# A change to a kernel

A Trainium2 kernel in raw Bass. Each change is traced through the code before it is run; then its result is given, and at the end why.

## The inputs

From the reference program:

~~~python
kernel_name = 'mk_seq_postln_d1_jaxref_r4_0ffbc5'
_drawn_inputs = setup_inputs
def setup_inputs(seed: int=0):
    np.random.seed(seed)
    _w = jnp.asarray
    def _L0_attn_setup():
        import math
        import jax, jax.numpy as jnp
        import numpy as np
        NUM_HEAD = 16
        EMB = 512
        HEAD_DIM = EMB // NUM_HEAD
        B, T = (2, 512)
        def get_slopes(n):
            start = 2 ** (-2 ** (-(math.log2(n) - 3)))
            return np.array([start * start ** i for i in range(n)], dtype=np.float32)
        key = jax.random.key(seed)
        ks = jax.random.split(key, 5)
        x = jax.random.normal(ks[0], (B, T, EMB), jnp.float32)
        def w(k, scale=0.02):
            return jax.random.normal(k, (EMB, EMB), jnp.float32) * scale
        return {'x': x, 'Wq': w(ks[1]), 'bq': jnp.zeros((EMB,), jnp.float32), 'Wk': w(ks[2]), 'bk': jnp.zeros((EMB,), jnp.float32), 'Wv': w(ks[3]), 'bv': jnp.zeros((EMB,), jnp.float32), 'Wo': w(ks[4], scale=0.02 / math.sqrt(24)), 'bo': jnp.zeros((EMB,), jnp.float32)}
    _L0_attn_in = _L0_attn_setup()
    def _L0_ffn_setup():
        import jax, jax.numpy as jnp
        import numpy as np
        D_MODEL = 512
        D_FF = 2048
        N_EXPERTS = 4
        B, S = (2, 512)
        key = jax.random.key(seed)
        ks = jax.random.split(key, 6)
        scale = 0.02
        return {'hidden_states': jax.random.normal(ks[0], (B, S, D_MODEL), dtype=jnp.float32), 'Wr': jax.random.normal(ks[1], (D_MODEL, N_EXPERTS), dtype=jnp.float32) * scale, 'br': jnp.zeros((N_EXPERTS,), dtype=jnp.float32), 'Wg': jax.random.normal(ks[2], (N_EXPERTS, D_MODEL, D_FF), dtype=jnp.float32) * scale, 'Wu': jax.random.normal(ks[3], (N_EXPERTS, D_MODEL, D_FF), dtype=jnp.float32) * scale, 'Wd': jax.random.normal(ks[4], (N_EXPERTS, D_FF, D_MODEL), dtype=jnp.float32) * scale}
    _L0_ffn_in = _L0_ffn_setup()
    _d = {'L0_attn_x': _L0_attn_in['x'], 'L0_attn_Wq': _L0_attn_in['Wq'], 'L0_attn_bq': _L0_attn_in['bq'], 'L0_attn_Wk': _L0_attn_in['Wk'], 'L0_attn_bk': _L0_attn_in['bk'], 'L0_attn_Wv': _L0_attn_in['Wv'], 'L0_attn_bv': _L0_attn_in['bv'], 'L0_attn_Wo': _L0_attn_in['Wo'], 'L0_attn_bo': _L0_attn_in['bo'], 'L0_ffn_Wr': _L0_ffn_in['Wr'], 'L0_ffn_br': _L0_ffn_in['br'], 'L0_ffn_Wg': _L0_ffn_in['Wg'], 'L0_ffn_Wu': _L0_ffn_in['Wu'], 'L0_ffn_Wd': _L0_ffn_in['Wd']}
    _x0 = _d['L0_attn_x']
    _d['L0_attn_x'] = jax.random.normal(jax.random.fold_in(jax.random.key(seed), 1), (4, 512, 512), dtype=_x0.dtype)
    del _x0
    return _d
def setup_inputs(seed=0):
    import zlib
    import numpy as np
    out = dict(_drawn_inputs(seed))
    spreads = {'L0_attn_bq': (0.0, 0.8),
     'L0_attn_bk': (0.0, 0.8),
     'L0_attn_bv': (0.0, 0.8),
     'L0_attn_bo': (0.0, 0.1),
     'L0_ffn_br': (0.0, 0.394)}
    factors = {'L0_attn_Wq': 8.0, 'L0_attn_Wk': 8.0, 'L0_attn_Wv': 4.601, 'L0_attn_Wo': 3.733}
    for name, (base, spread) in spreads.items():
        noise = np.random.default_rng([zlib.crc32(name.encode()), seed]).standard_normal(out[name].shape)
        drawn = base * np.exp(spread * noise) if base else spread * noise
        out[name] = jnp.asarray(drawn.astype(out[name].dtype))
    for name, factor in factors.items():
        out[name] = (out[name] * factor).astype(out[name].dtype)
    return out
~~~

## The kernel

This version passes the check below. Parts that the changes do not touch are left out, as marked.

~~~python
import math
from collections import deque
from contextlib import ExitStack
import numpy as np
import concourse.bass as bass
from concourse import mybir
F32 = mybir.dt.float32
F32R = mybir.dt.float32r
I32 = mybir.dt.int32
U32 = mybir.dt.uint32
ALU = mybir.AluOpType
ACT = mybir.ActivationFunctionType
AX_X = mybir.AxisListType.X
P = 128
NB, SEQ, D = 4, 512, 512
NH = 16
HD = D // NH
GH = P // HD
KT = D // P
QT = SEQ // P
NG = NB * (NH // GH)
GPB = NH // GH
NT = NB * QT
NE, FF = 4, 2048
NS = NT + NE - 1
# ... lines 26 to 34 stand in the diff
C_LANE = C_FIRST + SW + 1
N_SMALL = C_LANE + P
WK, WQ, WV, WO = range(4)
FIRST = {WK: P, WQ: P, WV: 2 * P, WO: D}
UNIT_TILES = ((3,), (0, 1), (2,))
UNITS = [(g, h, tiles) for g in range(NG) for h in range(GH) for tiles in UNIT_TILES]
U = len(UNITS)
PER_HEAD = len(UNIT_TILES)
PER_GROUP = GH * PER_HEAD
T0 = NT - QT
LAST = NB - 1
DONE = (GPB - 1) * GH
# ... lines 47 to 52 left out
R_ROWS = R_LANE + QT + 1
# ... lines 54 to 60 left out
    at = 0
# ... lines 62 to 64 left out
def slopes():
    start = 2 ** (-2 ** (-(math.log2(NH) - 3)))
    return [float(np.float32(start * start ** i)) for i in range(NH)]
def cost_of(job):
    kind, t = job[0], job[1]
    return {"xT": [53] * 4, "K": [213] * 12, "Q": [213] * 12, "V": [107] * 24, "bv_wo": [213] * 12,
            "OT": [53] * (3 if t // QT == LAST else 4), "OP": [213] * (9 if t // QT == LAST else 12),
            "x1t": [53] * 4, "logit": [107] * 8, "OT_last": [53] * 4, "OP_rest": [213] * 3}[kind]
class Plan:
    def __init__(self):
        self.number, self.bank, self.before, self.act_number = {}, {}, {}, {}
# ... lines 76 to 81 left out
    def add(self, job, banks):
        n = len(self.number)
        self.number[job] = n + 1
        bank = n % banks
        self.bank[job] = bank
        self.before[job] = self.used.get(bank)
# ... lines 88 to 90 left out
def row_jobs(b, n):
    kinds = ((0, "OT"), (1, "OP"), (3, "logit"), (2, "x1t"))
    return [(kind, b * QT + n - lag) for lag, kind in kinds if 0 <= n - lag < QT]
def make_plan():
    plan = Plan()
    first = [("xT", 0, k) for k in range(KT)] + [("K", 0), ("Q", 0), ("V", 0, 0), ("V", 0, 1)]
    for job in first:
        plan.add(job, 2)
# ... lines 99 to 197 left out
    for job in list(queue):
        plan.add(job, 6)
# ... lines 200 to 203 left out
    for job in plan.tail:
        plan.add(job, 6)
    return plan
def build(nc, x, Wq, bq, Wk, bk, Wv, bv, Wo, bo, Wr, br, Wg, Wu, Wd,
# ... lines 208 to 213 left out
    with ExitStack() as ctx:
        ctx.enter_context(nc.allow_non_contiguous_dma(reason="small vectors laid across partitions"))
        def semaphore(name):
            return ctx.enter_context(nc.semaphore(name))
        banks = [ctx.enter_context(nc.psum_tensor(f"bank{i}", [P, 512], F32)) for i in range(8)]
        side_banks = banks[6:8] + banks[0:4]
# ... lines 220 to 222 left out
            def put(self, name, shape, dtype):
                t = nc.alloc_sbuf_tensor_at(name, shape, dtype, offset=self.at)
                self.at += (4 * int(np.prod(shape[1:])) + 31) // 32 * 32
                return t
        keep = Map(nc._sbuf_addr_for_side("left"))
        ident = keep.put("ident", [P, P], F32)
# ... lines 229 to 240 left out
        top = nc._sbuf_addr_for_side("right") // 32 * 32 - 4 * 2 * QT * D
        x_tok = Map(top).put("x_tok", [P, 2, QT, D], F32)
        raw_at = top + 4 * QT * D
# ... lines 244 to 246 left out
        p1 = Map(keep.at)
# ... lines 248 to 252 left out
        dist = p1.put("dist", [P, SEQ], F32)
        late = Map(p1.at)
        lane_hot = late.put("lane_hot", [P, NT, P], F32R)
        inside = late.put("inside", [P, NT, SW + 1], F32)
        placed = late.put("placed", [P, NT, 3, SW], F32R)
        xT_hi = p1.put("xT_hi", [P, KT, SEQ], F32R)
        xT_lo = p1.put("xT_lo", [P, KT, SEQ], F32R)
        qk_hi = p1.put("qk_hi", [P, 2, SEQ], F32R)
# ... lines 261 to 281 stand in the diff
        early = Map(p1.at)
        w_raw = early.put("w_raw", [P, 4, KT, D], F32)
        qscale = early.put("qscale", [P, D], F32)
        before = early.put("before", [P, P], F32)
        ones = early.put("ones", [P, P], F32)
        o_tok = p1.put("o_tok", [P, 2, QT, D], F32)
# ... lines 288 to 308 left out
        s_ident = semaphore("identity_loaded")
# ... lines 310 to 312 left out
        s_set = semaphore("constants_set")
# ... lines 314 to 316 left out
        s_whi, s_wlo = semaphore("w_hi_done"), semaphore("w_lo_done")
        s_wo_hi, s_wo = semaphore("wo_hi_done"), semaphore("wo_split")
        s_bv_hi, s_bv = semaphore("bv_hi_done"), semaphore("bv_split")
        s_xbo = semaphore("bias_added_to_x")
# ... lines 321 to 327 stand in the diff
        s_logit0 = semaphore("logit_half_added")
        s_st, s_mv, s_ln = semaphore("stats_done"), semaphore("moments_done"), semaphore("row_normalised")
        s_var, s_rstd = semaphore("variance_guarded"), semaphore("rstd_done")
        s_route = semaphore("routing_step")
# ... lines 332 to 346 left out
        def done(*job):
            return plan.number[job]
        W_ORDER = [(WK, 0), (WQ, 0), (WV, 0), (WK, 1), (WQ, 1), (WV, 1)]
        w_count = {w: n + 1 for n, w in enumerate(W_ORDER)}
        xT_count = {b: done("xT", b, KT - 1) for b in range(NB)}
        kqv_done = max(done("K", NG - 1), done("Q", NG - 1), done("V", NG // 2 - 1, 1))
# ... lines 353 to 356 left out
        def scores_count(g, h):
            return (g * GH + h + 1) * PER_HEAD
# ... lines 359 to 362 left out
        def residual(t):
            b, i = divmod(t, QT)
# ... lines 365 to 369 left out
        def o_heads(t):
            b = t // QT
            return b * NH + (DONE if b == LAST else NH)
# ... lines 373 to 379 left out
        number, found = banks[2][:, 0:NS], route[:, POS, :, :].rearrange("p t e -> p (t e)")[:, 0:NS]
        def sync(sp):
# ... lines 382 to 388 left out
            def load_stacks(g, h):
                sp.wait_ge(s_side_dve, max(done("K", g), done("Q", g)))
                if g:
                    sp.wait_ge(s_scores, scores_count(g - 1, h))
                rows = slice(h * HD, (h + 1) * HD)
                for stack, n, parts in ((k_stack, WK, (qk_hi, qk_hi, qk_lo)), (q_stack, WQ, (qk_hi, qk_lo, qk_hi))):
# ... lines 395 to 419 left out
            sp.dma_start(ident[:, :], c_ident).then_inc(s_ident, 16)
# ... lines 421 to 441 left out
            for u in range(U + 3):
                if x_due <= NB and plan.flushed.get(("OP", (x_due - 2) * QT + QT - 1), U + 9) <= u:
                    sp.wait_ge(s_side_dve, done("OP", (x_due - 2) * QT + QT - 1))
# ... lines 445 to 475 left out
        def tensor(pe):
            def products(bank_ap, st_hi, st_lo, mv_hi, mv_lo, tiles, i0, i1):
                steps = [(a, b, k) for k in tiles for a, b in ((st_hi, mv_hi), (st_lo, mv_hi), (st_hi, mv_lo))]
                for i in range(i0, min(i1, len(steps))):
                    a, b, k = steps[i]
                    mm = pe.matmul(bank_ap, a(k), b(k), start=(i == 0), stop=(i == len(steps) - 1))
                return mm
            def side(job, i0, i1):
# ... lines 484 to 493 left out
                if kind == "xT":
                    k = job[2]
                    if i0 == 0:
                        pe.wait_ge(s_ident, 16)
                        pe.wait_ge(s_x[t % 2], x_count(t))
                    for j in range(i0, i1):
                        mm = pe.transpose(bank[:, j * P:(j + 1) * P], x_tok[:, (t + 1) % 2, j, k * P:(k + 1) * P], ident[:, :])
                elif kind in ("K", "Q"):
                    n, m = {"K": WK, "Q": WQ}[kind], t % GPB
                    cols = slice(m * P, (m + 1) * P)
                    if i0 == 0:
                        pe.wait_ge(s_whi, w_count[n, part_of(n, m)])
                        pe.wait_ge(s_wlo, w_count[n, part_of(n, m)])
                        pe.wait_ge(s_side_dve, xT_count[t // GPB])
                    mm = products(bank[:, :], lambda k: w_hi[n][:, k, cols], lambda k: w_lo[n][:, k, cols],
                                  lambda k: xT_hi[:, k, :], lambda k: xT_lo[:, k, :], range(KT), i0, i1)
                elif kind == "V":
                    half = job[2]
                    heads = slice(t * 2 * P % D, t * 2 * P % D + 2 * P)
                    if i0 == 0:
                        w = w_count[WV, 0 if heads.stop <= FIRST[WV] else 1]
                        pe.wait_ge(s_whi, w)
                        pe.wait_ge(s_wlo, w)
                        pe.wait_ge(s_side_dve, xT_count[t * 2 // GPB])
                    for n in range(2):
                        j = slice((2 * half + n) * P, (2 * half + n + 1) * P)
                        a, b = max(i0 - 12 * n, 0), min(i1 - 12 * n, 12)
                        if a < b:
                            mm = products(bank[:, n * 2 * P:(n + 1) * 2 * P],
                                          lambda k: xT_hi[:, k, j], lambda k: xT_lo[:, k, j],
                                          lambda k: w_hi[WV][:, k, heads], lambda k: w_lo[WV][:, k, heads], range(KT), a, b)
                elif kind == "bv_wo":
                    if i0 == 0:
                        pe.wait_ge(s_bv, 1)
                        pe.wait_ge(s_wo, 1)
                    mm = products(bank[:, :], lambda k: oT_hi[:, 0, k, :], lambda k: oT_lo[:, 0, k, :],
                                  lambda k: w_hi[WO][:, k, :], lambda k: w_lo[WO][:, k, :], range(KT), i0, i1)
                elif kind == "OT":
                    b, i = divmod(t, QT)
                    if i0 == 0:
                        pe.wait_ge(s_o, o_heads(t))
                    for k in range(i0, i1):
                        mm = pe.transpose(bank[:, k * P:(k + 1) * P], o_tok[:, b % 2, i, k * P:(k + 1) * P], ident[:, :])
                elif kind == "OT_last":
                    pe.wait_ge(s_o, NB * NH)
                    for i in range(QT):
                        mm = pe.transpose(bank[:, i * P:(i + 1) * P], o_tok[:, LAST % 2, i, (KT - 1) * P:], ident[:, :])
                elif kind == "OP":
                    if i0 == 0:
                        pe.wait_ge(s_side_dve, done("OT", t))
                        pe.wait_ge(s_wo, 1)
                    mm = products(bank[:, :], lambda k: oT_hi[:, t % 2, k, :], lambda k: oT_lo[:, t % 2, k, :],
                                  lambda k: w_hi[WO][:, k, :], lambda k: w_lo[WO][:, k, :],
                                  range(KT if t < T0 else KT - 1), i0, i1)
                elif kind == "OP_rest":
                    pe.wait_ge(s_side_dve, done("OT_last", 0))
                    mm = products(bank[:, :], lambda k: oT_hi[:, 0, t % QT, :], lambda k: oT_lo[:, 0, t % QT, :],
                                  lambda k: w_hi[WO][:, k, :], lambda k: w_lo[WO][:, k, :], [KT - 1], i0, i1)
                elif kind == "x1t":
                    if i0 == 0:
                        pe.wait_ge(s_ln, t + 1)
                    for k in range(i0, i1):
                        mm = pe.transpose(bank[:, k * P:(k + 1) * P], x1_row(t)[:, k * P:(k + 1) * P], ident[:, :])
                else:
                    w2 = wr_split[:, :, :, :].rearrange("p k s e -> p k (s e)")
                    if i0 == 0:
                        pe.wait_ge(s_side_dve, done("x1t", t))
                        pe.wait_ge(s_wr, 1)
                    for q in range(i0, i1):
                        k, st = q // 2, (x1T_hi, x1T_lo)[q % 2]
                        mm = pe.matmul(bank[:, 0:2 * NE], st[:, t % 2, k, :], w2[:, k, :], start=(q == 0), stop=(q == 2 * KT - 1))
                if i1 == len(cost_of(job)):
                    mm.then_inc(s_side, 1)
            def unit_scores(u):
                g, h, tiles = UNITS[u]
                bank = banks[u % 2]
                if u % PER_HEAD == 0:
# ... lines 571 to 573 left out
                for i, at, width in spans(tiles):
                    mm = pe.matmul(bank[:, at:at + width], q_stack[:, h, i * P:(i + 1) * P], k_stack[:, h, 0:width],
                                   start=True, stop=True)
                mm.then_inc(s_scores, 1)
            def unit_transpose(u):
                blocks = sum(i + 1 for i in UNITS[u][2])
                bank = banks[2 + u % 2]
                pe.wait_ge(s_exp, u + 1)
                if u >= 2:
                    pe.wait_ge(s_pTlo, u - 1)
                for j in range(blocks):
                    mm = pe.transpose(bank[:, j * P:(j + 1) * P], probs[:, u % 2, j * P:(j + 1) * P], ident[:, :])
                mm.then_inc(s_pT, 1)
            def unit_values(u):
                g, h, tiles = UNITS[u]
                hd = g * GH + h
                bank = banks[4 + hd % 2]
# ... lines 591 to 602 stand in the diff
            def head_values(hd):
# ... lines 604 to 611 stand in the diff
            for u in range(U + 3):
                if u < U:
                    unit_scores(u)
                if 2 <= u < U + 2:
                    unit_transpose(u - 2)
# ... lines 617 to 619 left out
                if u >= 3:
                    unit_values(u - 3)
                    if u >= 4 + PER_HEAD and (u - 4) % PER_HEAD == 0:
                        head_values((u - 4) // PER_HEAD - 1)
# ... lines 624 to 626 left out
            head_values(NB * NH - 1)
# ... lines 628 to 631 left out
            pe.matmul(banks[1][:, 0:NT * NE], ones_r[:, :], hot_pad[:, NT - 1:, :].rearrange("p t e -> p (t e)"),
                      start=True, stop=True).then_inc(s_counts, 1)
            for n in range(NT):
                mm = pe.matmul(banks[0][:, 0:NT * NE], (ones_r if n else before_r)[:, :],
                               hot_pad[:, NT - 1 - n:2 * NT - 1 - n, :].rearrange("p t e -> p (t e)"),
                               start=(n == 0), stop=(n == NT - 1))
            mm.then_inc(s_rank, 1)
            pe.wait_ge(s_placed, 3)
            for t in range(NT):
                if t % NB == 0:
                    pe.wait_ge(s_route, R_LANE + t // NB + 1)
                mm = pe.matmul(banks[2][:, 0:3 * SW], lane_hot[:, t, :], placed[:, t, :, :].rearrange("p k s -> p (k s)"),
                               start=(t == 0), stop=(t == NT - 1))
            mm.then_inc(s_listed, 1)
            registers = {}
            def split_rows(s):
                bank = banks[4 + s % 3]
# ... lines 649 to 651 left out
                for k in range(KT):
                    mm = pe.transpose(bank[:, k * P:(k + 1) * P], y[:, s, k * P:(k + 1) * P], ident[:, :])
                mm.then_inc(s_xsT, 1)
            def up_pair(c, pr):
                idx = c * NPAIR + pr
                bank = banks[U_BANKS[idx % 3]]
# ... lines 658 to 667 left out
                for n, s in enumerate(PAIRS[pr]):
# ... lines 669 to 676 left out
                    for q, (a, w, k) in enumerate(seq):
                        mm = pe.matmul(bank[:, n * 2 * P:(n + 1) * 2 * P], a[:, s, k, :],
                                       up_w[w][k][:, :, :].rearrange("p a f -> p (a f)")[:, bass.ds(at, 2 * P)],
                                       start=(q == 0), stop=(q == len(seq) - 1))
                mm.then_inc(s_up, 1)
            def transpose_pair(c, pr):
# ... lines 683 to 687 left out
                for n in range(len(PAIRS[pr])):
                    mm = pe.transpose(bank[:, n * P:(n + 1) * P], h_tok[:, idx % 2, n, :], ident[:, :])
                mm.then_inc(s_hT, 1)
            def down_slot(c, s):
                idx = c * NS + s
                bank = banks[D_BANKS[idx % 3]]
# ... lines 694 to 699 left out
                for q, (a, w) in enumerate(((hT_hi, 0), (hT_lo, 0), (hT_hi, 1))):
                    mm = pe.matmul(bank[:, :], a[:, s, :],
                                   down_w[w][:, :, :].rearrange("p a f -> p (a f)")[:, bass.ds(at, D)],
                                   start=(q == 0), stop=(q == 2))
                mm.then_inc(s_down, 1)
# ... lines 705 to 713 left out
        def scalar(act):
            def split_weight(n, part):
# ... lines 716 to 720 left out
                act.activation(w_hi[n][:, :, cols], w_raw[:, n, :, cols], ACT.Copy).then_inc(s_whi, 1)
            def take(job):
# ... lines 723 to 726 left out
                act.wait_ge(s_side, plan.number[job])
                if kind == "xT":
                    if t:
                        act.wait_ge(s_side, max(done("K", t * GPB - 1), done("Q", t * GPB - 1), done("V", t * GPB // 2 - 1, 1)))
                    hi = act.activation(xT_hi[:, job[2], :], bank[:, :], ACT.Copy)
                elif kind in ("K", "Q"):
                    n, m = {"K": WK, "Q": WQ}[kind], t % GPB
# ... lines 734 to 736 left out
                    else:
                        for h in range(GH):
                            act.wait_ge(s_stack[h], stack_count(t - 1))
                    hi = act.activation(qk_hi[:, n, :], bank[:, :], ACT.Identity, bias=bias_col[:, n, m:m + 1])
                elif kind == "V":
                    j = slice(2 * job[2], 2 * job[2] + 2)
                    if t >= 2:
                        act.wait_ge(s_pv, (2 * t - 2) * PER_GROUP)
                    hi = act.activation(v[:, t % 2, j, :, 0:HD],
                                        bank[:, :].rearrange("p (j h d) -> p j h d", j=2, h=2 * GH), ACT.Copy)
                elif kind == "OT":
                    n = (KT if t < T0 else KT - 1) * P
                    if t >= 2:
                        act.wait_ge(s_side, done("OP", t - 2))
                    hi = act.activation(oT_hi[:, t % 2, :, :].rearrange("p k n -> p (k n)")[:, 0:n], bank[:, 0:n], ACT.Copy)
                elif kind == "OT_last":
                    act.wait_ge(s_side, done("OP", NT - 1))
                    hi = act.activation(oT_hi[:, 0, :, :].rearrange("p k n -> p (k n)"), bank[:, :], ACT.Copy)
                else:
                    if t >= 2:
                        act.wait_ge(s_side, done("logit", t - 2))
                    hi = act.activation(x1T_hi[:, t % 2, :, :].rearrange("p k n -> p (k n)"), bank[:, :], ACT.Copy)
# ... lines 759 to 773 stand in the diff
                act.wait_ge(s_pT, u + 1)
                if u >= 2:
                    act.wait_ge(s_pv, u - 1)
                act.activation(pT_hi[:, u % 2, 0:blocks * P], banks[2 + u % 2][:, 0:blocks * P], ACT.Copy).then_inc(s_pThi, 1)
            def head_copied(hd):
# ... lines 779 to 791 stand in the diff
                if c:
                    act.wait_ge(s_up, c * NPAIR)
                else:
                    act.wait_ge(s_side, kqv_done)
                for k in range(KT):
                    act.activation(up_w[0][k][:, e, :], up_raw[:, idx % NUPS, k, :, :].rearrange("p g f -> p (g f)"),
                                   ACT.Copy).then_inc(s_uphi, 1)
# ... lines 799 to 810 left out
            for u in range(U + 3):
# ... lines 812 to 814 left out
                    unit_transposed(u - 2)
                if u < U:
                    unit_exp(u)
                    if u // PER_GROUP == NG - 1 and u % PER_GROUP in (1, 3):
                        split_up(0, u % PER_GROUP // 2)
# ... lines 820 to 828 stand in the diff
                split_up(0, e)
            for job in plan.tail[1 + QT:]:
                take(job)
            act.wait_ge(s_route, R_DIFF)
            act.activation(rt(EXPD), rt(DIFF), ACT.Exp).then_inc(s_expd, 1)
            def split_rows(s):
                act.wait_ge(s_xsT, s + 1)
                act.activation(xsT_hi[:, s, :, :].rearrange("p k n -> p (k n)"), banks[4 + s % 3][:, :],
                               ACT.Copy).then_inc(s_xsThi, 1)
            def split_down(c, e):
# ... lines 839 to 842 left out
                act.activation(down_w[0][:, e, :], down_raw[:, idx % NDS, :], ACT.Copy).then_inc(s_dhi, 1)
            def gate_pair(c, pr):
                idx, m = c * NPAIR + pr, len(PAIRS[pr])
                gu = banks[U_BANKS[idx % 3]][:, 0:m * 2 * P].rearrange("p (s g f) -> p s g f", s=m, g=2)
# ... lines 847 to 850 left out
            def transposed_pair(c, pr):
# ... lines 852 to 855 left out
                act.activation(hT_hi[:, 2 * pr:2 * pr + m, :].rearrange("p s f -> p (s f)"),
                               banks[T_BANKS[idx % 2]][:, 0:m * P], ACT.Copy).then_inc(s_hThi, 1)
# ... lines 858 to 872 left out
        def vector(dve):
            def split_weight(n, part):
                cols = columns(n, part)
                dve.wait_ge(s_whi, w_count[n, part])
                dve.tensor_tensor(w_lo[n][:, :, cols], w_raw[:, n, :, cols], w_hi[n][:, :, cols].bitcast(F32),
                                  ALU.subtract).then_inc(s_wlo, 1)
            def take(job):
# ... lines 880 to 883 left out
                else:
                    dve.wait_ge(s_side, plan.number[job])
                if kind == "xT":
                    lo = dve.tensor_tensor(xT_lo[:, job[2], :], bank[:, :], xT_hi[:, job[2], :].bitcast(F32), ALU.subtract)
                elif kind in ("K", "Q"):
                    n, m = {"K": WK, "Q": WQ}[kind], t % GPB
                    lo = dve.scalar_tensor_tensor(qk_lo[:, n, :], bank[:, :], bias_col[:, n, m:m + 1],
                                                  qk_hi[:, n, :].bitcast(F32), ALU.add, ALU.subtract)
                elif kind == "V":
                    j = slice(2 * job[2], 2 * job[2] + 2)
                    lo = dve.tensor_tensor(v[:, t % 2, j, :, HD:2 * HD],
                                           bank[:, :].rearrange("p (j h d) -> p j h d", j=2, h=2 * GH),
                                           v[:, t % 2, j, :, 0:HD].bitcast(F32), ALU.subtract)
                elif kind == "bv_wo":
                    dve.wait_ge(s_const2, 16 * 5)
                    lo = dve.tensor_tensor(bo_row[:, :], bank[:, :], bo_row[:, :], ALU.add)
                elif kind in ("OT", "OT_last"):
# ... lines 901 to 904 left out
                elif kind in ("OP", "OP_rest"):
                    dve.wait_ge(s_xbo, t // QT + 1)
                    if kind == "OP_rest":
                        dve.wait_ge(s_side_dve, done("OP", t))
                    elif 2 <= t < T0:
                        dve.wait_ge(s_ln, t - 1)
                    lo = dve.tensor_tensor(summed(t), bank[:, :], residual(t), ALU.add)
# ... lines 912 to 914 left out
                else:
                    dve.tensor_tensor(logits[:, t, :], bank[:, 0:NE], br_row[:, :], ALU.add).then_inc(s_logit0, 1)
                    dve.wait_ge(s_logit0, t + 1)
                    lo = dve.tensor_tensor(logits[:, t, :], bank[:, NE:2 * NE], logits[:, t, :], ALU.add)
                lo.then_inc(s_side_dve, 1)
            def moments(t):
                dve.wait_ge(s_side_dve, done("OP_rest" if t >= T0 else "OP", t))
# ... lines 922 to 924 left out
            def normalise(t):
                dve.wait_ge(s_rstd, t + 1)
                if NX <= t < T0:
                    dve.wait_ge(s_x1[t % NX], x1_count(t - NX))
                    dve.wait_ge(s_side, done("x1t", t - NX))
                dve.tensor_scalar(x1_row(t), summed(t), mv[:, t % 2, 0:1], rstd[:, t % 2, 1:2],
                                  ALU.subtract, ALU.mult).then_inc(s_ln, 1)
            def unit_biased(u):
# ... lines 933 to 936 left out
                if u >= 2:
                    dve.wait_ge(s_exp, u - 1)
                for i, at, width in spans(tiles):
                    bi = dve.tensor_tensor_reduce(
                        out=scores[:, u % 2, at:at + width], in0=banks[u % 2][:, at:at + width], in1=dist[:, SEQ - width:SEQ],
                        scale=-SLOPE[(g % GPB) * GH + h], scalar=3e38, op0=ALU.add, op1=ALU.min,
                        accum_out=neg_max[:, u % 2, i:i + 1])
                bi.then_inc(s_biased, 1)
            def unit_transposed(u):
                blocks = sum(i + 1 for i in UNITS[u][2])
                dve.wait_ge(s_pThi, u + 1)
# ... lines 948 to 961 stand in the diff
            split_weight(WQ, 0)
            take(("K", 0))
            split_weight(WV, 0)
            take(("Q", 0))
# ... lines 966 to 970 left out
            for u in range(U + 3):
# ... lines 972 to 981 left out
                if u >= 4 + PER_HEAD and (u - 4) % PER_HEAD == 0:
                    head_values((u - 4) // PER_HEAD - 1)
            head_values(NB * NH - 1)
# ... lines 985 to 992 left out
            for job in plan.tail[1 + QT:]:
# ... lines 994 to 999 left out
            dve.wait_ge(s_side_dve, done("logit", NT - 1))
            step(dve.tensor_reduce(mx, logits[:, :, :], AX_X, ALU.max))
            step(dve.tensor_tensor(rt(EQ), logits[:, :, :], mx.unsqueeze(2).to_broadcast([P, NT, NE]), ALU.is_equal))
            step(dve.tensor_tensor(rt(DIFF), logits[:, :, :], mx.unsqueeze(2).to_broadcast([P, NT, NE]), ALU.subtract))
            assert steps[0] == R_DIFF
            step(dve.tensor_copy(hot_pad[:, NT - 1:, 0], route[:, EQ, :, 0]))
            step(dve.tensor_scalar(taken, route[:, EQ, :, 0], -1.0, 1.0, ALU.mult, ALU.add))
            for j in range(1, NE):
                step(dve.tensor_tensor(hot_pad[:, NT - 1:, j], route[:, EQ, :, j], taken, ALU.mult))
# ... lines 1009 to 1012 left out
            step(dve.tensor_reduce(route[:, W, :, 1], rt(EXPD), AX_X, ALU.add))
            step(dve.reciprocal(weight, route[:, W, :, 1]))
            dve.wait_ge(s_counts, 1)
            step(dve.tensor_reduce(count, banks[1][:, 0:NT * NE].rearrange("p (t e) -> p e t", e=NE), AX_X, ALU.add))
            full = route[:, FULL, :, :].rearrange("p t e -> p (t e)").rearrange("p (e t) -> p e t", e=NE)
            step(dve.tensor_tensor(full, count.unsqueeze(2).to_broadcast([P, NE, NT]),
                                   small[:, C_FULL:C_FULL + NT].unsqueeze(1).to_broadcast([P, NE, NT]), ALU.is_gt))
            step(dve.tensor_reduce(ends, full, AX_X, ALU.add))
            for j in range(1, NE):
                step(dve.tensor_tensor(ends[:, j:j + 1], ends[:, j:j + 1], ends[:, j - 1:j], ALU.add))
            step(dve.memset(begins[:, 0:1], 0.0))
            step(dve.tensor_scalar(begins[:, 1:NE], ends[:, 0:NE - 1], float(P), None, ALU.mult))
            dve.wait_ge(s_rank, 1)
            step(dve.tensor_tensor(rt(POS), banks[0][:, 0:NT * NE].rearrange("p (t e) -> p t e", e=NE),
                                   begins.unsqueeze(1).to_broadcast([P, NT, NE]), ALU.add))
# ... lines 1028 to 1037 left out
            for n in range(QT):
                tiles = slice(n * NB, (n + 1) * NB)
                dve.tensor_tensor(lane_hot[:, tiles, :], small[:, C_LANE:C_LANE + P].unsqueeze(1).to_broadcast([P, NB, P]),
                                  lane_of[:, tiles].unsqueeze(2).to_broadcast([P, NB, P]), ALU.is_equal).then_inc(s_route, 1)
# ... lines 1042 to 1067 left out
            def gate_pair(c, pr):
                idx, m = c * NPAIR + pr, len(PAIRS[pr])
                gu = banks[U_BANKS[idx % 3]][:, 0:m * 2 * P].rearrange("p (s g f) -> p s g f", s=m, g=2)
# ... lines 1071 to 1073 left out
                for n, s in enumerate(PAIRS[pr]):
                    hh = dve.scalar_tensor_tensor(h_tok[:, idx % 2, n, :], gu[:, n, 1, :], row_weight[:, s:s + 1],
                                                  silu[:, idx % 2, n, :], ALU.mult, ALU.mult)
                hh.then_inc(s_h, 1)
            def transposed_pair(c, pr):
                idx, m = c * NPAIR + pr, len(PAIRS[pr])
                dve.wait_ge(s_hThi, idx + 1)
                dve.tensor_tensor(hT_lo[:, 2 * pr:2 * pr + m, :].rearrange("p s f -> p (s f)"),
                                  banks[T_BANKS[idx % 2]][:, 0:m * P],
                                  hT_hi[:, 2 * pr:2 * pr + m, :].rearrange("p s f -> p (s f)").bitcast(F32),
                                  ALU.subtract).then_inc(s_hTlo, 1)
            def add_down(c, s):
# ... lines 1086 to 1089 left out
                dve.tensor_tensor(y[:, s, :], banks[D_BANKS[idx % 3]][:, :], y[:, s, :], ALU.add).then_inc(s_y, 1)
# ... lines 1091 to 1095 left out
            def final_row(s):
# ... lines 1097 to 1102 left out
                dve.tensor_scalar(out_rows_sb[s % LN_BUFS][:, :], y[:, s, :], mv[:, s % 2, 0:1], rstd[:, s % 2, 1:2],
                                  ALU.subtract, ALU.mult).then_inc(s_fln, 1)
# ... lines 1105 to 1123 left out
                    if c == NC - 1:
                        final_moments(s)
                        if s >= 1:
                            final_row(s - 1)
            final_row(NS - 1)
# ... lines 1129 to 1135 stand in the diff
            for part in range(2):
                cols = columns(WQ, part)
                pool.wait_ge(s_w[WQ, part], 16)
                pool.tensor_tensor(w_raw[:, WQ, :, cols], w_raw[:, WQ, :, cols],
                                   qscale[:, cols].unsqueeze(1).to_broadcast([P, KT, cols.stop - cols.start]),
                                   ALU.mult).then_inc(s_wq, 1)
# ... lines 1142 to 1146 left out
            pool.wait_ge(s_set, 1)
            pool.tensor_copy(before_r[:, :], before[:, :])
            pool.tensor_copy(ones_r[:, :], ones[:, :]).then_inc(s_counting, 1)
# ... lines 1150 to 1152 left out
            pool.tensor_tensor(w_lo[WO][:, :, :], w_raw[:, WO, :, :], w_hi[WO][:, :, :].bitcast(F32),
                               ALU.subtract).then_inc(s_wo, 1)
            pool.wait_ge(s_whi, w_count[WV, 1])
            pool.wait_ge(s_wlo, w_count[WV, 1])
            bv_cols = bias_col[:, 2, :].unsqueeze(2).to_broadcast([P, KT, P])
# ... lines 1158 to 1160 left out
            def add_bias_to_x(b):
                pool.wait_ge(s_side_dve, max(done("bv_wo", 0), xT_count[b]))
                for j in range(QT):
                    add = pool.tensor_tensor(x_tok[:, (b + 1) % 2, j, :], x_tok[:, (b + 1) % 2, j, :], bo_row[:, :], ALU.add)
                add.then_inc(s_xbo, 1)
            def inverse_deviation(t):
                pool.wait_ge(s_mv, t + 1)
# ... lines 1168 to 1184 stand in the diff
                    if c and e == 0 and k == 0:
                        continue
                    pool.wait_ge(s_uphi, idx * KT + k + 1)
                    pool.tensor_tensor(up_w[1][k][:, e, :], up_raw[:, idx % NUPS, k, :, :].rearrange("p g f -> p (g f)"),
                                       up_w[0][k][:, e, :].bitcast(F32), ALU.subtract).then_inc(s_uplo, 1)
            for u in range(U + 3):
                g, step = u // PER_GROUP, u % PER_GROUP
                if u in plan.moments_at:
                    inverse_deviation(plan.moments_at[u])
                if u == PER_GROUP:
# ... lines 1195 to 1205 stand in the diff
                split_up(0, e)
            w_cols = weight.unsqueeze(2).to_broadcast([P, NT, SW])
            pool.wait_ge(s_route, R_LANE)
            pool.tensor_tensor(placed[:, :, 1, :], inside[:, :, 0:SW], w_cols, ALU.mult).then_inc(s_placed, 1)
            pool.tensor_tensor(inside[:, :, 0:SW], inside[:, :, 0:SW], w_cols, ALU.mult).then_inc(s_placed, 1)
# ... lines 1211 to 1221 left out
            def final_deviation(s):
                pool.wait_ge(s_fmv, s + 1)
                pool.tensor_scalar(rstd[:, s % 2, 0:1], mv[:, s % 2, 1:2], EPS, None, ALU.add).then_inc(s_fvar, 1)
# ... lines 1225 to 1250 left out
def constants():
    p, c = np.arange(P)[:, None], np.arange(SEQ)[None, :]
    dist = np.where(c - (SEQ - P) > p, MASKED, c - (SEQ - 1)).astype(np.float32)
    scale = np.array([1.0 / (math.sqrt(HD) * s) for s in slopes()], np.float32)
    per_col = np.repeat(scale, HD)
# ... lines 1256 to 1283 left out
~~~

## The check

Each version is built for the chip and then run in the instruction-level simulator with its race detector on. The run must end, and the outputs must be finite and agree with the reference within bounds. A version can fail by a data race, a semaphore race, a deadlock, NaN or inf, wrong values, a read of memory that it has not written, or a refusal by the build. The simulator fills memory that was never written with NaN and refuses most reads of bytes that still belong to an earlier tile.

## Change 1, to the kernel above

~~~diff
--- before.py
+++ after.py
@@ -26,9 +26,9 @@
 SW = NS + NS % 2
 NC = FF // P
 TRASH = 4096
+VW = 2 * HD + 1
 EPS = 1e-5
 MASKED = -1e30
-NRS = 4
 C_FULL, C_SLOT, C_TOKEN = 0, NT, NT + NS
 C_QSCALE = C_TOKEN + NT
 C_FIRST = C_QSCALE + KT
@@ -261,21 +261,19 @@
         qk_lo = p1.put("qk_lo", [P, 2, SEQ], F32R)
         k_stack = p1.put("k_stack", [3 * HD, GH, SEQ], F32R)
         q_stack = p1.put("q_stack", [3 * HD, GH, SEQ], F32R)
-        v = p1.put("v", [P, 2, QT, 2 * GH, 2 * HD], F32R)
+        v = p1.put("v", [P, 2, QT, 2 * GH, VW], F32R)
         scores = p1.put("scores", [P, 2, SEQ], F32)
         probs = p1.put("probs", [P, 2, SEQ], F32)
         pT_hi = p1.put("pT_hi", [P, 2, SEQ], F32R)
         pT_lo = p1.put("pT_lo", [P, 2, SEQ], F32R)
-        pvT = p1.put("pvT", [2 * HD, SEQ], F32)
+        pvT = p1.put("pvT", [VW, SEQ], F32)
+        fold = p1.put("fold", [VW, HD + 1], F32)
         bo_row = p1.put("bo_row", [P, D], F32)
-        pv_hi = p1.put("pv_hi", [P, 2, QT, HD], F32)
-        pv_sum = p1.put("pv_sum", [P, 2, QT, HD], F32)
         bias_col = p1.put("bias_col", [P, 3, GPB], F32)
         wr = p1.put("wr", [P, KT, NE], F32)
         wr_split = p1.put("wr_split", [P, KT, 2, NE], F32R)
         br_row = p1.put("br_row", [P, NE], F32)
         neg_max = p1.put("neg_max", [P, 2, QT], F32)
-        row_sum = p1.put("row_sum", [P, NRS, QT], F32)
         row_inv = p1.put("row_inv", [P, 2, QT], F32)
         before_r = p1.put("before_r", [P, P], F32R)
         ones_r = p1.put("ones_r", [P, P], F32R)
@@ -321,7 +319,8 @@
         s_stack = [semaphore(f"stacks_loaded{h}") for h in range(GH)]
         s_scores, s_biased, s_exp = semaphore("scores_done"), semaphore("biased_done"), semaphore("exp_done")
         s_pT, s_pThi, s_pTlo = semaphore("pT_done"), semaphore("pT_hi_done"), semaphore("pT_lo_done")
-        s_pv, s_pvhi, s_pvsum = semaphore("pv_done"), semaphore("pv_hi_copied"), semaphore("pv_summed")
+        s_pv, s_fold = semaphore("pv_done"), semaphore("fold_set")
+        s_vones = semaphore("ones_column_set")
         s_o, s_pvT, s_back = semaphore("o_done"), semaphore("pvT_copied"), semaphore("values_transposed")
         s_inv = semaphore("row_inverse_done")
         s_side, s_side_act, s_side_dve = semaphore("side_done"), semaphore("side_hi_taken"), semaphore("side_taken")
@@ -591,12 +590,15 @@
                 pe.wait_ge(s_pTlo, u + 1)
                 if u % (2 * PER_GROUP) == 0:
                     pe.wait_ge(s_side_dve, done("V", g // 2, 1))
+                if u == 0:
+                    pe.wait_ge(s_vones, 2 * QT)
+                    pe.wait_ge(s_fold, 3)
                 if u % PER_HEAD == 0 and hd >= 2:
-                    pe.wait_ge(s_pvsum, hd - 1)
+                    pe.wait_ge(s_o, hd - 1)
                 for i, at, _ in spans(tiles):
                     for j in range(i + 1):
                         for part in (pT_hi, pT_lo):
-                            mm = pe.matmul(bank[0:2 * HD, i * P:(i + 1) * P], v[:, g // 2 % 2, j, g % 2 * GH + h, :],
+                            mm = pe.matmul(bank[0:VW, i * P:(i + 1) * P], v[:, g // 2 % 2, j, g % 2 * GH + h, :],
                                            part[:, u % 2, at + j * P:at + (j + 1) * P],
                                            start=(j == 0 and part is pT_hi), stop=(j == i and part is pT_lo))
                 mm.then_inc(s_pv, 1)
@@ -604,8 +606,8 @@
                 bank = banks[4 + hd % 2]
                 pe.wait_ge(s_pvT, hd + 1)
                 for i in range(QT):
-                    mm = pe.transpose(bank[:, i * 2 * HD:(i + 1) * 2 * HD], pvT[:, i * P:(i + 1) * P],
-                                      ident[0:2 * HD, 0:2 * HD])
+                    mm = pe.matmul(bank[:, i * (HD + 1):(i + 1) * (HD + 1)], pvT[:, i * P:(i + 1) * P], fold[:, :],
+                                   start=True, stop=True)
                 mm.then_inc(s_back, 1)
             for job in list(plan.number)[0:KT + 4]:
                 side(job, 0, len(cost_of(job)))
@@ -759,15 +761,12 @@
                 hi.then_inc(s_side_act, 1)
             def unit_exp(u):
                 g, h, tiles = UNITS[u]
-                hd = g * GH + h
                 act.wait_ge(s_biased, u + 1)
                 if u >= 2:
                     act.wait_ge(s_pT, u - 1)
-                if u % PER_HEAD == 0 and hd >= NRS:
-                    act.wait_ge(s_inv, hd - NRS + 1)
                 for i, at, width in spans(tiles):
                     ex = act.activation(probs[:, u % 2, at:at + width], scores[:, u % 2, at:at + width], ACT.Exp, scale=-1.0,
-                                        bias=neg_max[:, u % 2, i:i + 1], accum_out=row_sum[:, hd % NRS, i:i + 1])
+                                        bias=neg_max[:, u % 2, i:i + 1])
                 ex.then_inc(s_exp, 1)
             def unit_transposed(u):
                 blocks = sum(i + 1 for i in UNITS[u][2])
@@ -779,13 +778,7 @@
                 act.wait_ge(s_pv, (hd + 1) * PER_HEAD)
                 if hd >= 1:
                     act.wait_ge(s_back, hd)
-                act.activation(pvT[:, :], banks[4 + hd % 2][0:2 * HD, :], ACT.Copy).then_inc(s_pvT, 1)
-            def head_values(hd):
-                parts = banks[4 + hd % 2][:, 0:QT * 2 * HD].rearrange("p (i s d) -> p i s d", i=QT, s=2)
-                act.wait_ge(s_back, hd + 1)
-                if hd >= 2:
-                    act.wait_ge(s_pvsum, hd - 1)
-                act.activation(pv_hi[:, hd % 2, :, :], parts[:, :, 0, :], ACT.Copy).then_inc(s_pvhi, 1)
+                act.activation(pvT[:, :], banks[4 + hd % 2][0:VW, :], ACT.Copy).then_inc(s_pvT, 1)
             def split_up(c, e):
                 idx = c * NE + e
                 act.wait_ge(s_upraw[idx % NUPS], 32 * (idx // NUPS + 1))
@@ -820,9 +813,6 @@
                 if u >= 3:
                     if (u - 3) % PER_HEAD == PER_HEAD - 1:
                         head_copied((u - 3) // PER_HEAD)
-                    if u >= 4 + PER_HEAD and (u - 4) % PER_HEAD == 0:
-                        head_values((u - 4) // PER_HEAD - 1)
-            head_values(NB * NH - 1)
             for job in plan.after_loop + plan.tail[0:1 + QT]:
                 take(job)
             for e in range(NUPS, NE):
@@ -948,14 +938,26 @@
                 dve.tensor_tensor(pT_lo[:, u % 2, 0:blocks * P], banks[2 + u % 2][:, 0:blocks * P],
                                   pT_hi[:, u % 2, 0:blocks * P].bitcast(F32), ALU.subtract).then_inc(s_pTlo, 1)
             def head_values(hd):
-                parts = banks[4 + hd % 2][:, 0:QT * 2 * HD].rearrange("p (i s d) -> p i s d", i=QT, s=2)
-                dve.wait_ge(s_exp, (hd + 1) * PER_HEAD)
+                g, h = divmod(hd, GH)
+                b, m = divmod(g, GPB)
+                sums = banks[4 + hd % 2][:, 0:QT * (HD + 1)].rearrange("p (i d) -> p i d", i=QT)
+                dve.wait_ge(s_back, hd + 1)
                 if hd >= 2:
                     dve.wait_ge(s_o, hd - 1)
-                dve.reciprocal(row_inv[:, hd % 2, :], row_sum[:, hd % NRS, :]).then_inc(s_inv, 1)
-                dve.wait_ge(s_pvhi, hd + 1)
-                dve.tensor_tensor(pv_sum[:, hd % 2, :, :], parts[:, :, 1, :], pv_hi[:, hd % 2, :, :],
-                                  ALU.add).then_inc(s_pvsum, 1)
+                dve.reciprocal(row_inv[:, hd % 2, :], sums[:, :, HD]).then_inc(s_inv, 1)
+                if hd == 0:
+                    dve.wait_ge(s_wo, 1)
+                    dve.wait_ge(s_wlo, len(W_ORDER))
+                if b >= 2 and g % GPB == 0 and h == 0:
+                    dve.wait_ge(s_side, done("OT", (b - 2) * QT + QT - 1))
+                dve.wait_ge(s_inv, hd + 1)
+                dve.tensor_tensor(o_tok[:, b % 2, :, m * P + h * HD:m * P + (h + 1) * HD], sums[:, :, 0:HD],
+                                  row_inv[:, hd % 2, :].unsqueeze(2).to_broadcast([P, QT, HD]), ALU.mult).then_inc(s_o, 1)
+            dve.wait_ge(s_set, 1)
+            dve.wait_ge(s_ident, 16)
+            for n in range(2):
+                dve.tensor_copy(fold[n * HD:(n + 1) * HD, 0:HD], ident[n * HD:(n + 1) * HD, n * HD:(n + 1) * HD]).then_inc(s_fold, 1)
+            dve.tensor_copy(fold[2 * HD:VW, HD:HD + 1], ident[2 * HD:VW, 2 * HD:VW]).then_inc(s_fold, 1)
             for k in range(KT):
                 take(("xT", 0, k))
             split_weight(WK, 0)
@@ -1129,7 +1131,12 @@
         def gpsimd(pool):
             pool.memset(mhalf[:, :], -0.5)
             pool.memset(ones[:, :], 1.0)
+            pool.memset(fold[:, :], 0.0)
             pool.memset(hot_pad[:, :, :].bitcast(F32), 0.0).then_inc(s_set, 1)
+            pool.wait_ge(s_set, 1)
+            for n in range(2):
+                for j in range(QT):
+                    pool.tensor_copy(v[:, n, j, :, 2 * HD], ones[:, 0:2 * GH]).then_inc(s_vones, 1)
             pool.wait_ge(s_const, 16 * 5)
             pool.tensor_tensor(bias_col[:, 1, :], bias_col[:, 1, :], small[:, C_QSCALE:C_QSCALE + KT],
                                ALU.mult).then_inc(s_bq, 1)
@@ -1168,17 +1175,6 @@
                 pool.tensor_scalar(rstd[:, t % 2, 0:1], mv[:, t % 2, 1:2], EPS, None, ALU.add).then_inc(s_var, 1)
                 pool.wait_ge(s_var, t + 1)
                 pool.tensor_tensor(rstd[:, t % 2, 1:2], rstd[:, t % 2, 0:1], mhalf[:, :], ALU.pow).then_inc(s_rstd, 1)
-            def head_values(hd):
-                g, h = divmod(hd, GH)
-                b, m = divmod(g, GPB)
-                if hd == 0:
-                    pool.wait_ge(s_wo, 1)
-                    pool.wait_ge(s_wlo, len(W_ORDER))
-                pool.wait_ge(s_pvsum, hd + 1)
-                if b >= 2 and g % GPB == 0 and h == 0:
-                    pool.wait_ge(s_side, done("OT", (b - 2) * QT + QT - 1))
-                pool.tensor_tensor(o_tok[:, b % 2, :, m * P + h * HD:m * P + (h + 1) * HD], pv_sum[:, hd % 2, :, :],
-                                   row_inv[:, hd % 2, :].unsqueeze(2).to_broadcast([P, QT, HD]), ALU.mult).then_inc(s_o, 1)
             def split_up(c, e):
                 idx = c * NE + e
                 for k in range(KT):
@@ -1195,11 +1191,8 @@
                     add_bias_to_x(0)
                 if u < U and g == NG - 1 and step in (1, 3):
                     split_up(0, step // 2)
-                if u >= 4 + PER_HEAD and (u - 4) % PER_HEAD == 0:
-                    head_values((u - 4) // PER_HEAD - 1)
                 if u < U and step == PER_GROUP - 1 and g % GPB == GPB - 1 and g + 1 < NG:
                     add_bias_to_x(g // GPB + 1)
-            head_values(NB * NH - 1)
             for t in range(T0, NT):
                 inverse_deviation(t)
             for e in range(NUPS, NE):
~~~

### Trace

1. Hunks, in order.
   - Constants: `VW = 65`; `NRS` removed.
   - SBUF map: `v` rows grow from 64 to 65 words, `pvT` goes to 65 partitions, `fold` [65, 33] F32 is added; `pv_hi`, `pv_sum`, `row_sum` go.
   - Semaphores: `s_pvhi`, `s_pvsum` go; `s_fold`, `s_vones` arrive.
   - PE `unit_values`: new waits at u == 0, bank reuse now on `s_o`, 65-row output.
   - PE `head_values`: a product with `fold` into 33-column blocks replaces the transpose.
   - ACT: `accum_out` and the `s_inv` wait go; `pvT` copy takes 65 rows; `head_values` goes.
   - DVE: `head_values` takes the sum column and writes `o_tok`; three `fold` copies at the start.
   - Pool: `fold` memset, eight ones-column copies; `head_values` goes.

2. Space. `v` was 2·4·8·64·4 = 16384 B and becomes 16640. `fold` takes 132, padded to 160. Freed: 1024 + 1024 + 64. The net is 256 + 160 − 2112 = −1696 B, so `p1.at` falls. `early` and `o_tok` both start at the same `p1.at`, so their mutual overlap is unchanged. `late` needs 8192 + 1344 + 3840 = 13376 B, inside the 16384 B of `xT_hi` and `xT_lo`, which did not move. Later layouts in omitted lines are not judged.

3. Who writes `fold`? Pool memsets all 65 × 33, then the `hot_pad` memset increments `s_set`. Does that increment cover the earlier memset? The Trainium skill's GPSIMD page says each core starts the next instruction after its own share, and an instruction completes when all eight cores are done; so completion of `hot_pad` implies `fold` and `ones` are complete. DVE waits `s_set` 1 and `s_ident` 16. The copies are rows 0–31, rows 32–63 and row 64 column 32, the last from `ident[64:65, 64:65]`. Start partitions 0, 32 and 64 match between source and destination. Each increments `s_fold`: 3, the value PE awaits at u == 0. Every other `fold` word is zero, so no NaN enters the product.

4. The ones column. Pool waits `s_set`, then for n in 0..1 and j in 0..3 copies `ones[:, 0:8]` into `v[:, n, j, :, 64]`: both are [128, 8]. Eight increments meet `s_vones, 2 * QT` = 8. The destination is F32R, written by a Pool copy just as `ones_r` is. ACT writes columns 0:32 and DVE 32:64, so later V jobs never overwrite column 64, in either slot. PE waits once, and both slots are complete by then. No bytes are shared with the unordered V writers.

5. The values product. `v[..., :]` supplies 65 stationary columns, the moving part 128, the output `bank[0:65, i*128:(i+1)*128]`. Units write i = 3, then 0 and 1, then 2, so all 512 columns exist when ACT waits `s_pv` 3·(hd+1). Starting one i clears bits over the bank and three quadrants, but other i groups are closed by then; their data remains. An even count is padded for F32R moving operands (`SW`); here the moving count is 128, even. The odd 65 is a stationary count, and the skill states no parity rule for it.

6. The fold product. Stationary `pvT[:, i*P:(i+1)*P]` has K = 65, M = 128; moving `fold` has K = 65, N = 33; both are F32. Output d < 32 is row d + row 32+d, the hi and lo value sum; output 32 is row 64, the sum of (pT_hi + pT_lo)·1. That equals the softmax denominator over j ≤ i, since the spans cover the same widths and masked entries exponentiate to zero. Blocks end at 4·33 = 132 columns, one bank. The write into the bank ACT read is ordered by `s_pvT`, hd + 1.

7. DVE `head_values`. `sums` is [128, 4, 33]; `sums[:, :, 32]` is [128, 4], matching `row_inv[:, hd % 2, :]`. It waits `s_back` hd+1. The `s_inv` wait of hd+1 separates the reciprocal from its use. The multiply has one PSUM input and one SBUF input, legal under the PSUM page. Reusing `row_inv` at hd = 2 waits `s_o` 1, which the multiply of head 0 raised. The denominator is positive, as the row maximum contributes about 1.

8. Bank reuse. At hd = 2 PE waits `s_o` 1, the last DVE read of bank 4. At hd = 3 it waits 2, for bank 5; at hd = 63 it waits 62, for head 61. DVE is the only incrementer. The reads by reciprocal and multiply both finish before that count. `pvT` is single: ACT waits `s_back` hd before overwriting it.

9. Could DVE stall forever? Head k is handled at loop u = 3k + 7 on both PE and DVE; PE needs head hd−2 at u = 3hd + 3, while DVE handled it at 3hd + 1. The old DVE code already depended on `s_back` through `s_pvhi`, at the same place. For the last head both engines call it after the loop, reaching `s_o` 64 for `OT_last`. `o_heads` 60 is met at u = 3·59 + 7 = 184, as before in DVE position.

10. New DVE waits. `s_wlo` 6 is raised by DVE itself: are all splits issued before u = 7? Lines 966 to 970 and 972 to 981 are omitted; Pool's pre-loop waits on count 6 show the target is reached, but not where in DVE's order. Nothing printed places a split later. `s_wo` comes from Pool before its loop and needs no DVE head. For b = 2, hd = 32 at u = 103, DVE waits OT(3). The load of x for batch 2 waits OP(3), and its xT is needed before u = 96, so PE has issued OT(3).

11. `o_tok` covers 16384 B, the WK and WQ quarters of `w_raw`. ACT's reads precede each DVE split through `s_whi`, and Pool's scaling precedes ACT's read. The Pool guard moved intact with the write. `neg_max` reuse still rests on `s_exp` u−1; `row_sum` had no other printed user. The removed `s_exp` wait guarded only that buffer.

12. Weighing: no printed fault remains. The riskiest new access is PE's overwrite of banks 4 and 5, closed by `pe.wait_ge(s_o, hd - 1)`; the residual doubts are the omitted position of the last splits and the 65-column F32R operand. The forecast is a pass.

Verdict before the run: it passes the check (chance of passing: 84 in 100).

### Result

The version passed the check. It also gave the right result on a Trainium2 chip.

## Why change 1 passed

A near version failed with a data race:

~~~text
RaceCondition: Serialization hazard (Pool instruction with Q7 core 2 reading SBUF partitions 32-47 then Pool instruction with Q7 core 0 reading SBUF partitions 32-47): the earlier instruction is Pool instruction #16 and engine Pool is only synchronized with Pool instructions through #8 when the current instruction issues; two Q7 cores both reading, or both writing, the same 16 SBUF partitions at the same time can corrupt data and hang the Pool engine (seen on trn2 hardware). Make the Pool engine wait for the earlier instruction's completion before it issues the current one.
Earlier instruction:
[cut]
~~~

From that version to this one (the hunks that bear on the fault; 2 others are left out):

~~~diff
--- before.py
+++ after.py
@@ -952,4 +954,9 @@
                 dve.tensor_tensor(o_tok[:, b % 2, :, m * P + h * HD:m * P + (h + 1) * HD], sums[:, :, 0:HD],
                                   row_inv[:, hd % 2, :].unsqueeze(2).to_broadcast([P, QT, HD]), ALU.mult).then_inc(s_o, 1)
+            dve.wait_ge(s_set, 1)
+            dve.wait_ge(s_ident, 16)
+            for n in range(2):
+                dve.tensor_copy(fold[n * HD:(n + 1) * HD, 0:HD], ident[n * HD:(n + 1) * HD, n * HD:(n + 1) * HD]).then_inc(s_fold, 1)
+            dve.tensor_copy(fold[2 * HD:VW, HD:HD + 1], ident[2 * HD:VW, 2 * HD:VW]).then_inc(s_fold, 1)
             for k in range(KT):
                 take(("xT", 0, k))
@@ -1130,9 +1137,5 @@
             for n in range(2):
                 for j in range(QT):
-                    pool.tensor_copy(v[:, n, j, :, 2 * HD], ones[:, 0:2 * GH])
-            pool.wait_ge(s_ident, 16)
-            for n in range(2):
-                pool.tensor_copy(fold[n * HD:(n + 1) * HD, 0:HD], ident[n * HD:(n + 1) * HD, n * HD:(n + 1) * HD])
-            pool.tensor_copy(fold[2 * HD:VW, HD:HD + 1], ident[2 * HD:VW, 2 * HD:VW]).then_inc(s_fold, 1)
+                    pool.tensor_copy(v[:, n, j, :, 2 * HD], ones[:, 0:2 * GH]).then_inc(s_vones, 1)
             pool.wait_ge(s_const, 16 * 5)
             pool.tensor_tensor(bias_col[:, 1, :], bias_col[:, 1, :], small[:, C_QSCALE:C_QSCALE + KT],
~~~

The easiest place to break was the build of `fold`. Its rows start at partitions 0, 32 and 64, and the source is `ident` at the same starts. In this version those three `tensor_copy` calls run on DVE, and each printed Pool instruction that the change adds, the `fold` memset and the eight ones-column copies, starts at partition 0. Core k therefore keeps the same 16 partitions in each of them.

The near version issued the `fold` copies on Pool behind the ones-column copies, with only `pool.wait_ge(s_ident, 16)` between. That wait says nothing about earlier Pool work. The message names core 2 and then core 0, both reading partitions 32-47. The pair is likely a ones-column copy reading `ones` from partition 0, then the copy of `ident[n * HD:(n + 1) * HD, n * HD:(n + 1) * HD]` with n = 1, whose core 0 starts at partition 32.

The deciding rule comes from the message: two Q7 cores may not both read, or both write, the same 16 partitions at once. The GPSIMD skill page adds that consecutive Pool instructions are no barrier between cores. On DVE the copies still need the zeroed `fold` and the loaded `ident`, which `dve.wait_ge(s_set, 1)` and `dve.wait_ge(s_ident, 16)` give; PE then waits for `s_fold` 3 and `s_vones` 8.

The trace in hindsight. The forecast was right. Steps 3 and 4 come closest to the deciding place: they trace who writes `fold` and the ones column, note the starts 0, 32 and 64, and cite independent Q7 cores. Neither asks what those starts would mean on Pool, so the hazard avoided by placing the copies on DVE is not closed. Step 12 puts the main risk at banks 4 and 5 instead, where the `s_o` wait does hold. Step 10 rests on left-out lines for the last weight splits, and the parity remark on `SW` in step 5 is a guess. The simulator run settles that the splits are reached, and the right result on the chip settles the 65-column stationary operand.

To carry over. When small copies at partition offsets such as 32 or 64 are added next to full-height Pool instructions, check which Q7 core serves each 16 partitions in both, reads included, and whether Pool waits for the earlier one's completion.
